# A change to a kernel

A Trainium2 kernel in raw Bass. Each change is traced through the code before it is run; then its result is given, and at the end why.

## The inputs

From the reference program:

~~~python
kernel_name = 'mk_gnn_preln_d2_gnn_r8_674d9d'
~~~

The reference program's inputs, by name, type and shape:

~~~text
x: float32 [12500, 128]
src: int32 [200000]
dst: int32 [200000]
edge_attr_16: float32 [200000, 16]
edge_attr_6: float32 [200000, 6]
L0_gnn_W_rbf: float32 [128, 6]
L0_gnn_W1: float32 [128, 128]
L0_gnn_b1: float32 [128]
L0_gnn_W2: float32 [128, 128]
L0_gnn_b2: float32 [128]
L1_gnn_W1: float32 [272, 128]
L1_gnn_b1: float32 [128]
L1_gnn_W2: float32 [128, 128]
L1_gnn_b2: float32 [128]
L1_gnn_W3: float32 [256, 128]
L1_gnn_b3: float32 [128]
L1_gnn_W4: float32 [128, 128]
L1_gnn_b4: float32 [128]
~~~

## The kernel

This version passes the check below. Parts that the changes do not touch are left out, as marked.

~~~python
from contextlib import ExitStack
import numpy as np
import concourse.bass as bass
from concourse import mybir
F32 = mybir.dt.float32
BF16 = mybir.dt.bfloat16
I32 = mybir.dt.int32
ALU = mybir.AluOpType
ACT = mybir.ActivationFunctionType
AX_X = mybir.AxisListType.X
N_NODES, N_EDGES, HID = 12500, 200000, 128
N_RBF, N_EF = 6, 16
LN_EPS = 1e-5
RSQRT_SEED, NEWTON = 0x5F3759DF, 3
P = 128
ROWS = 125
NODE_TILES = N_NODES // ROWS
BT = 4
SPLIT = ROWS // 16 * 16
BN = BT * ROWS
BLOCKS = NODE_TILES // BT
PIECES = 5
PIECE_TILES = NODE_TILES // PIECES
PIECE_BLOCKS = BLOCKS // PIECES
POOL_TILES, DVE_TILES = BT, 2 * BT
K = 8
CHUNK = K * P
FULL = N_EDGES // CHUNK
TAIL = N_EDGES - FULL * CHUNK
TAIL_K = 4
TAIL_ROWS = TAIL // TAIL_K
N_CHUNKS = FULL + 1
RING = 4
GROUPS = N_CHUNKS // RING
OCTET = 2 * RING
OCTETS = GROUPS // 2
LEAD = 2
LAST_LEAD = 2
LEFT = BLOCKS - (OCTETS - 1)
WINDOW = P - N_EF
MIN_P = FULL // 3
assert OCTETS * 2 + 1 == GROUPS and LEFT == 2
assert TAIL_K * TAIL_ROWS == TAIL and GROUPS * RING == N_CHUNKS and MIN_P * 3 == FULL
def gnn_kernel(nc, x, dst, ids, ids_tail, rbf, rbf_tail, ef, ef_tail, w_rbf_t, w1_t, b1, w2_t, b2,
               m1, mb1, m2, mb2, m3, mb3, m4, mb4, out):
    h_table = nc.dram_tensor("h_table", (N_NODES, HID), F32).ap()
    a_table = nc.dram_tensor("a_table", (N_NODES, HID), F32).ap()
    b_table = nc.dram_tensor("b_table", (N_NODES + WINDOW, HID), F32).ap()
    lo_table = nc.dram_tensor("lo_table", (1, N_CHUNKS), F32).ap()
    hi_table = nc.dram_tensor("hi_table", (1, N_CHUNKS), F32).ap()
    with ExitStack() as ctx:
        def sb(name, shape, dt=F32):
            return ctx.enter_context(nc.sbuf_tensor(name, shape, dt))
        def sem(name):
            return ctx.enter_context(nc.semaphore(name))
        def sems(name, n):
            return [sem(f"{name}{i}") for i in range(n)]
        acc = sb("acc", [P, N_NODES + WINDOW])
        node_x = sb("node_x", [ROWS, NODE_TILES * HID])
        node_h = sb("node_h", [P, NODE_TILES * HID])
        gath = sb("gath", [P, RING, K, HID])
        lhs = sb("lhs", [P, RING, CHUNK])
        onehot = sb("onehot", [P, 2, K, WINDOW])
        win_b = sb("win_b", [P, RING, HID])
        idst = sb("idst", [P, RING, 2 * K], I32)
        rel = sb("rel", [P, 2, K])
        iota_w = sb("iota_w", [P, WINDOW])
        chunk_lo = sb("chunk_lo", [P, N_CHUNKS])
        win_lo = sb("win_lo", [P, N_CHUNKS])
        base_i = sb("base_i", [1, N_CHUNKS], I32)
        hi_row = sb("hi_row", [1, N_CHUNKS])
        lo3 = sb("lo3", [MIN_P, 3])
        hi3 = sb("hi3", [MIN_P, 3])
        lo_t = sb("lo_t", [1, 1])
        hi_t = sb("hi_t", [1, 1])
        span = sb("span", [1, N_CHUNKS])
        span_max = sb("span_max", [1, 1])
        span_i = sb("span_i", [1, 1], I32)
        start_node = sb("start_node", [1, OCTET * (OCTETS + 1)])
        slack = sb("slack", [1, N_CHUNKS])
        slack_min = sb("slack_min", [1, 1])
        span_slack = sb("span_slack", [1, 1])
        early_i = sb("early_i", [1, 1], I32)
        sums = sb("sums", [P, WINDOW])
        sums2 = sb("sums2", [P, WINDOW])
        deg = sb("deg", [1, WINDOW])
        ident = sb("ident", [P, P])
        ident_h = sb("ident_h", [P, P], BF16)
        ones_h = sb("ones_h", [P, 1], BF16)
        stats = sb("stats", [ROWS, PIECE_TILES, 6])
        half_sum = sb("half_sum", [ROWS, PIECE_TILES])
        diff = sb("diff", [ROWS, PIECE_TILES])
        squares = sb("squares", [ROWS, PIECE_TILES])
        neg_mean = sb("neg_mean", [ROWS, PIECE_TILES])
        var_eps = sb("var_eps", [ROWS, PIECE_TILES])
        newton = sb("newton", [ROWS, PIECE_TILES])
        seed = sb("seed", [ROWS, PIECE_TILES], I32)
        rstd = sb("rstd", [ROWS, NODE_TILES])
        nmr = sb("nmr", [ROWS, NODE_TILES])
        w_rbf_s = sb("w_rbf_s", [N_RBF, HID])
        w1_s = sb("w1_s", [P, HID])
        w2_s = sb("w2_s", [P, HID])
        m1a_s = sb("m1a_s", [P, HID])
        m1b_s = sb("m1b_s", [P, HID])
        m2_s = sb("m2_s", [P, HID])
        m3a_s = sb("m3a_s", [P, HID])
        m3b_s = sb("m3b_s", [P, HID])
        m4_s = sb("m4_s", [P, HID])
        b1_s = sb("b1_s", [P, 1])
        mb3_s = sb("mb3_s", [P, 1])
        b2_s = sb("b2_s", [ROWS, HID])
        mb1_s = sb("mb1_s", [ROWS, HID])
        mb4_s = sb("mb4_s", [ROWS, HID])
        mb2_s = sb("mb2_s", [1, HID])
        psum = ctx.enter_context(nc.psum_tensor("psum", [P, 8, 512], F32))
        gflat = gath[:, :, :, :].rearrange("p r k f -> p (r k f)")
        dst3 = gflat[0:MIN_P, 0:3 * CHUNK].bitcast(I32).rearrange("p (k e) -> p k e", k=3)
        dst_t = gflat[0:1, 3 * CHUNK:3 * CHUNK + TAIL].bitcast(I32)
        lflat = lhs[:, :, :].rearrange("p r e -> p (r e)")
        u_buf = node_h[:, 0:BN]
        ht_buf = node_h[:, 512:512 + BN]
        h_buf = node_h[0:ROWS, 1024:1536]
        a_stage = node_h[0:ROWS, 1536:2048]
        b_stage = node_h[0:ROWS, 2048:2560]
        zeros = onehot[:, :, :, :].rearrange("p a k w -> p (a k w)")[0:WINDOW, 0:HID]
        ps_pre = psum[:, 0:2, :].rearrange("p a (k f) -> p (a k) f", f=HID)
        ps_oht = psum[:, 2, :].bitcast(BF16)
        ps_sum = psum[:, 3, 0:WINDOW]
        ps_deg = psum[0:1, 3, 256:256 + WINDOW]
        ps_proj = psum[:, 4, 0:WINDOW]
        ps_proj2 = psum[:, 5, 0:WINDOW]
        ps_w2 = psum[0:ROWS, 5, :]
        ps_t = psum[:, 5, 0:BN]
        ps_c = psum[:, 2, 0:BN]
        ps_a, ps_b = psum[0:ROWS, 6, :], psum[0:ROWS, 7, :]
        ps_w4 = psum[0:ROWS, 6, :]
        def node_tiles(ap, j0, n):
            return ap[0:ROWS, bass.ds(j0 * HID, n * HID)]
        def table_rows(t, j0, n):
            return t[bass.ds(j0 * ROWS, n * ROWS), :].rearrange("(j p) f -> p j f", p=ROWS)
        waited = {name: sem(f"waited_{name}") for name in ("dve", "pool", "sp", "act")}
        x_loaded = sems("x_loaded", PIECES)
        dst_loaded = sem("dst_loaded")
        weights_loaded = sem("weights_loaded")
        extremes_ready = sem("extremes_ready")
        extremes_stored = sem("extremes_stored")
        extremes_loaded = sem("extremes_loaded")
        span_steps = sem("span_steps")
        span_ready = sem("span_ready")
        consts_ready = sem("consts_ready")
        ident_zero = sem("ident_zero")
        ident_ready = sem("ident_ready")
        acc_zeroed = sem("acc_zeroed")
        zeros_ready = sem("zeros_ready")
# ... lines 155 to 169 left out
        window_step = sems("window_step", 2)
        window_ready = sems("window_ready", 2)
        rel_ready = sems("rel_ready", 2)
        onehot_ready = sems("onehot_ready", 2)
# ... lines 174 to 205 left out
        N_WEIGHTS = 15 + RING
        H_STORES = 32 * (PIECES + 2)
# ... lines 208 to 210 left out
        def act_blocks_done(n):
            return min(PIECE_BLOCKS * (n + 1), DVE_J0 // BT)
        from_one = [*mixed, *acc_added, *sums_copied, turned_copied, w2_done, x2_ready, ht_copied,
                    xh_ready, b_ready, c_ready, a_stored, b_stored, w4_done, y_ready]
        def done(n):
            return n + 1
        def sweeps(eng):
            eng.wait_ge(span_ready, 2)
            widest = eng.value_load(span_i[0:1, 0:1], min_val=0, max_val=N_NODES - 1)
            return widest // WINDOW + 1
        def steer(eng):
            return eng.value_load(early_i[0:1, 0:1], min_val=0, max_val=1)
        def shape_of(i, r):
            return (TAIL_K, TAIL_ROWS) if i is LAST and r == RING - 1 else (K, P)
        LAST = "last"
        def number(i):
            return GROUPS - 1 if i is LAST else i
        def following(i, r):
            if r + 1 < RING:
                return i, r + 1
            return None if i is LAST else (i + 1, 0)
        def gathered_count(i, r):
            return 16 * K * number(i) + 16 * shape_of(i, r)[0]
        block = ctx.enter_context(nc.Block())
        @block.sync
        def _(sp):
            def load_nodes(tile, table, j0, n, done):
                dram = table_rows(table, j0, n)
                on_chip = tile.rearrange("p (j f) -> p j f", f=HID)
                for lo, hi in ((0, SPLIT), (SPLIT, ROWS)):
                    sp.dma_start(on_chip[lo:hi], dram[lo:hi]).then_inc(done, 16)
            def store_nodes(table, j0, n, tile, done):
                dram = table_rows(table, j0, n)
                on_chip = tile.rearrange("p (j f) -> p j f", f=HID)
                for lo, hi in ((0, SPLIT), (SPLIT, ROWS)):
                    sp.dma_start(dram[lo:hi], on_chip[lo:hi]).then_inc(done, 16)
# ... lines 247 to 254 left out
            for tile, src in ((w_rbf_s[:, :], w_rbf_t), (w1_s[:, :], w1_t), (w2_s[:, :], w2_t),
                              (m1a_s[:, :], m1[0:HID, :]), (m1b_s[:, :], m1[HID:2 * HID, :]),
                              (m2_s[:, :], m2), (m3a_s[:, :], m3[0:HID, :]), (m3b_s[:, :], m3[HID:2 * HID, :]),
                              (m4_s[:, :], m4), (b1_s[:, :], b1), (mb3_s[:, :], mb3), (mb2_s[:, :], mb2),
                              (b2_s[:, :], b2.partition_broadcast(ROWS)), (mb1_s[:, :], mb1.partition_broadcast(ROWS)),
                              (mb4_s[:, :], mb4.partition_broadcast(ROWS))):
# ... lines 261 to 277 left out
            for ready, count, j0, n in ((dve_h_ready, 1, DVE_J0, DVE_TILES),
# ... lines 279 to 281 left out
                store_nodes(h_table, j0, n, node_tiles(node_h, j0, n), h_stored)
            n_sweeps = sweeps(sp)
            early = steer(sp)
            def load_chunk(layer, q, i, r):
                k, rows = shape_of(i, r)
# ... lines 287 to 294 left out
                else:
                    src = ef_tail if tail else ef[bass.ds(c * N_EF, N_EF), :]
                    sp.dma_start(lhs[WINDOW:P, r, 0:k * rows], src).then_inc(feats_loaded[1][r], 16)
                    sp.wait_ge(b_stored, done(32 * BLOCKS))
                    base = sp.value_load(base_i[0:1, bass.ds(c, 1)], min_val=0, max_val=N_NODES)
                    sp.dma_start(win_b[0:WINDOW, r, :], b_table[bass.ds(base, WINDOW), :]
                                 ).then_inc(feats_loaded[1][r], 16)
            def store_ab(j):
                sp.wait_ge(a_ready, j + 1)
                store_nodes(a_table, j * BT, BT, a_stage, a_stored)
                sp.wait_ge(b_ready, done(j + 1))
                store_nodes(b_table, j * BT, BT, b_stage, b_stored)
            def store_out(j):
                sp.wait_ge(y_ready, done(j + 1))
                store_nodes(out, j * BT, BT, node_tiles(node_x, j * BT, BT), out_stored)
            def edge_sweeps(layer, store_block):
                with sp.Fori(0, n_sweeps) as q:
                    sp.wait_ge(window_ready[layer], q + 1)
                    sp.sem_inc(waited["sp"], 1)
                    for s in range(2 * OCTET):
                        load_chunk(layer, q, s // RING, s % RING)
                    with sp.Fori(2, OCTETS) as p:
                        for s in range(OCTET):
                            load_chunk(layer, q, 2 * p + s // RING, s % RING)
                            if s == RING:
                                with sp.If(early > 0):
                                    store_block(p - 2)
                    for r in range(RING):
                        load_chunk(layer, q, LAST, r)
                with sp.Fori(early * (BLOCKS - LEFT - 1), BLOCKS) as j:
                    store_block(j)
            edge_sweeps(0, store_ab)
            sp.wait_ge(zeros_stored, 16)
            edge_sweeps(1, store_out)
            sp.wait_ge(out_stored, 32 * BLOCKS)
            sp.wait_ge(h_stored, H_STORES)
            sp.wait_ge(weights_loaded, 16 * N_WEIGHTS)
        @block.gpsimd
        def _(pool):
            nc.gpsimd.iota(iota_w[:, :], pattern=[[1, WINDOW]], base=0, channel_multiplier=0,
                           allow_small_or_imprecise_dtypes=True).then_inc(consts_ready, 1)
            nc.gpsimd.iota(start_node[:, :].rearrange("p (a b) -> p a b", b=OCTET),
                           pattern=[[BN, OCTETS + 1], [0, OCTET]], base=0, channel_multiplier=0,
                           allow_small_or_imprecise_dtypes=True).then_inc(consts_ready, 1)
            nc.gpsimd.memset(ones_h[:, :], 1.0).then_inc(consts_ready, 1)
            nc.gpsimd.memset(ident[:, :], 0.0).then_inc(ident_zero, 1)
            nc.gpsimd.memset(ident_h[:, :], 0.0).then_inc(ident_zero, 1)
            nc.gpsimd.memset(zeros, 0.0).then_inc(zeros_ready, 1)
            pool.wait_ge(ident_zero, 2)
            nc.gpsimd.affine_select(out=ident[:, :], in_=ident[:, :], compare_op=ALU.not_equal, fill=1.0,
                                    base=0, pattern=[[-1, P]], channel_multiplier=1).then_inc(ident_ready, 1)
            nc.gpsimd.affine_select(out=ident_h[:, :], in_=ident_h[:, :], compare_op=ALU.not_equal, fill=1.0,
                                    base=0, pattern=[[-1, P]], channel_multiplier=1).then_inc(ident_ready, 1)
            nc.gpsimd.memset(acc[:, :], 0.0).then_inc(acc_zeroed, 1)
            pool.wait_ge(norm_ready, PIECES)
            for j in range(POOL_J0, NODE_TILES):
                nc.gpsimd.tensor_scalar(node_h[0:ROWS, j * HID:(j + 1) * HID], node_x[:, j * HID:(j + 1) * HID],
                                        rstd[:, j:j + 1], nmr[:, j:j + 1], ALU.mult, ALU.add
                                        ).then_inc(pool_h_step, 1)
            pool.wait_ge(pool_h_step, POOL_TILES)
            hv = node_tiles(node_h, POOL_J0, POOL_TILES)
            nc.gpsimd.tensor_scalar(hv, hv, 0.0, None, ALU.max).then_inc(pool_h_ready, 1)
            n_sweeps = sweeps(pool)
            def gather_group(layer, table, q, i):
                for r in range(RING):
                    k, rows = shape_of(i, r)
                    pool.wait_ge(ids_loaded[layer][r], 16 * (q * GROUPS + number(i) + 1))
                    pool.sem_inc(waited["pool"], 1)
                    for t in range(k):
                        pool.indirect_dma_start(
                            out=gath[0:rows, r, t, :], out_offset=None, in_=table,
                            in_offset=bass.IndirectOffsetOnAxis(ap=idst[0:rows, r, t:t + 1], axis=0),
                        ).then_inc(gathered[layer][r], 16)
            def edge_sweeps(layer, table):
                pool.sem_inc(counted_anew[layer], 1)
                with pool.Fori(0, n_sweeps) as q:
                    with pool.Fori(0, GROUPS - 1) as i:
                        gather_group(layer, table, q, i)
                    gather_group(layer, table, q, LAST)
                    for r in range(RING):
                        pool.wait_ge(gathered[layer][r], gathered_count(LAST, r))
                    pool.wait_ge(mixed[layer], done((q + 1) * N_CHUNKS))
                    pool.sem_inc(waited["pool"], 1)
                    nc.gpsimd.inc_swdge_sem(gathered[layer], [gathered_count(LAST, r) for r in range(RING)],
                                            mode="sub")
                    pool.sem_inc(counted_anew[layer], 1)
            pool.wait_ge(h_stored, H_STORES)
            edge_sweeps(0, h_table)
            pool.wait_ge(a_stored, done(32 * BLOCKS))
            edge_sweeps(1, a_table)
        @block.scalar
        def _(act):
            for s in from_one:
                act.sem_inc(s, 1)
            def normalise(j):
                for t in range(BT):
                    col = bass.ds(j * BT + t, 1)
                    last = nc.scalar.activation(node_tiles(node_h, j * BT + t, 1), node_tiles(node_x, j * BT + t, 1),
                                                ACT.Relu, bias=nmr[:, col], scale=rstd[:, col])
                last.then_inc(h_ready, 1)
            for n in range(PIECES):
                act.wait_ge(norm_ready, n + 1)
                normalise(n * PIECE_BLOCKS)
                with act.Fori(n * PIECE_BLOCKS + 1, act_blocks_done(n)) as j:
                    normalise(j)
            n_sweeps = sweeps(act)
            early = steer(act)
            def copy_sums(layer, g):
                act.wait_ge(summed[layer], RING + g + 1)
                if layer == 1:
                    nc.scalar.copy(deg[:, :], ps_deg)
                nc.scalar.copy(sums[:, :], ps_sum).then_inc(sums_copied[layer], 1)
            def silu_block(j, layer, bias):
                act.wait_ge(w4_done if layer else w2_done, done(j))
                act.sem_inc(waited["act"], 1)
                nc.scalar.activation(u_buf, acc[:, bass.ds(j * BN, BN)], ACT.Silu, **bias
                                     ).then_inc(v_ready if layer else u_ready, 1)
            def normalise2(j):
                act.wait_ge(norm2_ready, j + 1)
                act.wait_ge(xh_ready, done(j))
                act.sem_inc(waited["act"], 1)
                for t in range(BT):
                    last = nc.scalar.activation(h_buf[:, t * HID:(t + 1) * HID], node_tiles(node_x, j * BT + t, 1),
                                                ACT.Relu, bias=nmr[:, t:t + 1], scale=rstd[:, t:t + 1])
                last.then_inc(h2_ready, 1)
            def copy_ht(j):
                act.wait_ge(ht_ready, j + 1)
                nc.scalar.copy(ht_buf, ps_t).then_inc(ht_copied, 1)
            def keep_c(j):
                act.wait_ge(c_done, j + 1)
                act.sem_inc(waited["act"], 1)
                nc.scalar.activation(acc[:, bass.ds(j * BN, BN)], ps_c, ACT.Identity, bias=mb3_s[:, 0:1]
                                     ).then_inc(c_ready, 1)
            def block_part0(s, j, q=None):
                if s == 2:
                    if q is not None:
                        act.wait_ge(acc_added[0], done(q * N_CHUNKS + OCTET * (j + 1) + LEAD))
                    silu_block(j, 0, {"bias": b1_s[:, 0:1]})
                if s == 5:
                    normalise2(j)
                    copy_ht(j)
                if s == 7:
                    keep_c(j)
            with act.Fori(0, n_sweeps) as q:
                for s in range(OCTET):
                    copy_sums(0, q * N_CHUNKS + s)
                with act.Fori(1, OCTETS) as p:
                    for s in range(OCTET):
                        copy_sums(0, q * N_CHUNKS + p * OCTET + s)
                        if s in (2, 5, 7):
                            with act.If(early > 0):
                                block_part0(s, p - 1, q)
                with act.If(early > 0):
                    act.wait_ge(acc_added[0], done(q * N_CHUNKS + OCTETS * OCTET - LAST_LEAD))
                    block_part0(2, BLOCKS - LEFT)
                for r in range(RING):
                    copy_sums(0, q * N_CHUNKS + OCTETS * OCTET + r)
                    if r == 0:
                        with act.If(early > 0):
                            block_part0(5, BLOCKS - LEFT)
                            block_part0(7, BLOCKS - LEFT)
            act.wait_ge(acc_added[0], done(n_sweeps * N_CHUNKS))
            with act.Fori(early * (BLOCKS - 1), BLOCKS) as j:
                for s in (2, 5, 7):
                    block_part0(s, j)
            def copy_turned(q, i, r):
                k, rows = shape_of(i, r)
                g = q * N_CHUNKS + RING * number(i) + r
                act.wait_ge(feats_loaded[1][r], 32 * (q * GROUPS + number(i) + 1))
                act.wait_ge(turned, g + 1)
                nc.scalar.copy(lhs[0:WINDOW, r, 0:k * rows], ps_oht[0:WINDOW, 0:k * rows]).then_inc(turned_copied, 1)
            def silu_messages(q, i, r):
                k, rows = shape_of(i, r)
                act.wait_ge(mixed[1], done(q * N_CHUNKS + RING * number(i) + r + 1))
                nc.scalar.activation(gath[0:rows, r, 0:k, :], gath[0:rows, r, 0:k, :], ACT.Silu
                                     ).then_inc(messages_ready, 1)
            def copy_projection(g):
                act.wait_ge(projected[1], g + 1)
                nc.scalar.copy(sums2[:, :], ps_proj).then_inc(projection_copied, 1)
            def step(q, i, r, first=False):
                g = q * N_CHUNKS + RING * number(i) + r
                if not first:
                    copy_projection(g - 1)
                silu_messages(q, i, r)
                if following(i, r):
                    copy_turned(q, *following(i, r))
                copy_sums(1, g)
            with act.Fori(0, n_sweeps) as q:
                copy_turned(q, 0, 0)
                for s in range(OCTET):
                    step(q, s // RING, s % RING, first=(s == 0))
                with act.Fori(1, OCTETS) as p:
                    for s in range(OCTET):
                        step(q, 2 * p + s // RING, s % RING)
                        if s == 2:
                            with act.If(early > 0):
                                act.wait_ge(acc_added[1], done(q * N_CHUNKS + OCTET * p + LEAD))
                                silu_block(p - 1, 1, {})
                with act.If(early > 0):
                    act.wait_ge(acc_added[1], done(q * N_CHUNKS + OCTETS * OCTET - LAST_LEAD))
                    silu_block(BLOCKS - LEFT, 1, {})
                for r in range(RING):
                    step(q, LAST, r)
                copy_projection((q + 1) * N_CHUNKS - 1)
            act.wait_ge(acc_added[1], done(n_sweeps * N_CHUNKS))
            with act.Fori(early * (BLOCKS - 1), BLOCKS) as j:
                silu_block(j, 1, {})
        @block.vector
        def _(dve):
            def tile_stats(j0, n):
                for t in range(n):
                    last = nc.vector.bn_stats(stats[:, t, :], node_tiles(node_x, j0 + t, 1))
                return last
            def rstd_of(n, at, step, before, ready):
                count = [before]
                def after(*instructions):
                    for ins in instructions:
                        ins.then_inc(step, 1)
                    count[0] += len(instructions)
                    dve.wait_ge(step, count[0])
                dve.wait_ge(step, before)
                mean_e, sq_e = stats[:, 0:n, 1], stats[:, 0:n, 2]
                mean_o, sq_o = stats[:, 0:n, 4], stats[:, 0:n, 5]
                hs, df, sq, nm = half_sum[:, 0:n], diff[:, 0:n], squares[:, 0:n], neg_mean[:, 0:n]
                ve, y, t = var_eps[:, 0:n], rstd[:, at:at + n], newton[:, 0:n]
                after(nc.vector.tensor_scalar(hs, mean_o, -0.5, None, ALU.mult),
                      nc.vector.tensor_tensor(df, mean_e, mean_o, ALU.subtract),
                      nc.vector.tensor_tensor(sq, sq_e, sq_o, ALU.add))
                after(nc.vector.scalar_tensor_tensor(out=nm, in0=mean_e, scalar=-0.5, in1=hs,
                                                     op0=ALU.mult, op1=ALU.add),
                      nc.vector.scalar_tensor_tensor(out=ve, in0=df, scalar=0.25, in1=df,
# ... lines 526 to 537 left out
            RSTD_STEPS = 9 + 3 * NEWTON
# ... lines 539 to 565 left out
            nc.vector.tensor_scalar(slack[:, last:N_CHUNKS], chunk_lo[0:1, last:N_CHUNKS],
                                    -float(BN * (BLOCKS - 1)), None, ALU.add).then_inc(span_steps, 1)
            nc.vector.tensor_scalar(span_slack[:, :], span_max[:, :], -1.0, float(WINDOW - 1), ALU.mult, ALU.add
                                    ).then_inc(span_steps, 1)
# ... lines 570 to 575 left out
            nc.vector.tensor_scalar(early_i[:, :], slack_min[:, :], 0.0, None, ALU.is_ge).then_inc(span_ready, 1)
            n_sweeps = sweeps(dve)
            early = steer(dve)
            def base_row(layer):
                nc.vector.tensor_scalar(base_i[:, :], win_lo[0:1, :], float(N_NODES), None, ALU.min
                                        ).then_inc(window_ready[layer], 1)
            def build_onehot(layer, q, i, r, chunks_summed):
                k, rows = shape_of(i, r)
                c = RING * number(i) + r
                dve.wait_ge(ids_loaded[layer][r], 16 * (q * GROUPS + number(i) + 1))
                nc.vector.tensor_scalar(rel[0:rows, r % 2, 0:k], idst[0:rows, r, k:2 * k],
                                        win_lo[0:rows, bass.ds(c, 1)], None, ALU.subtract).then_inc(rel_ready[layer], 1)
                dve.wait_ge(summed[layer], RING + chunks_summed)
                dve.wait_ge(rel_ready[layer], q * N_CHUNKS + c + 1)
                nc.vector.tensor_tensor(onehot[0:rows, r % 2, 0:k, :],
                                        rel[0:rows, r % 2, 0:k].unsqueeze(2).broadcast_to([rows, k, WINDOW]),
                                        iota_w[0:rows, :].unsqueeze(1).broadcast_to([rows, k, WINDOW]),
                                        ALU.is_equal).then_inc(onehot_ready[layer], 1)
            def mix(layer, q, i, r):
                k, rows = shape_of(i, r)
                g = q * N_CHUNKS + RING * number(i) + r
                dve.wait_ge(products_ready[layer], g + 1)
                dve.wait_ge(gathered[layer][r], gathered_count(i, r))
                gv = gath[0:rows, r, 0:k, :]
                nc.vector.tensor_tensor(gv, gv, ps_pre[0:rows, 0:k, :], ALU.add if layer else ALU.mult
                                        ).then_inc(mixed[layer], 1)
            def add_window(layer, q, c):
                g = q * N_CHUNKS + c
                base = dve.value_load(base_i[0:1, bass.ds(c, 1)], min_val=0, max_val=N_NODES)
                dve.wait_ge(updated if layer else projected[0], g + 1)
                dve.wait_ge(acc_added[layer], done(g))
                av = acc[:, bass.ds(base, WINDOW)]
                nc.vector.tensor_tensor(av, av, ps_proj2 if layer else ps_proj, ALU.add
                                        ).then_inc(acc_added[layer], 1)
            def take_x2(j):
                dve.wait_ge(w2_done, done(j + 1))
                xb = node_tiles(node_x, j * BT, BT)
                nc.vector.tensor_tensor(xb, xb, ps_w2, ALU.add).then_inc(x2_ready, 1)
                dve.wait_ge(x2_ready, done(j + 1))
                dve.sem_inc(waited["dve"], 1)
                tile_stats(j * BT, BT).then_inc(stats2_step, 1)
                rstd_of(BT, 0, stats2_step, j * (RSTD_STEPS + 1) + 1, norm2_ready)
            def take_residual(j):
                dve.wait_ge(h2_ready, j + 1)
                xb = node_tiles(node_x, j * BT, BT)
                nc.vector.tensor_tensor(xb, xb, h_buf, ALU.add).then_inc(xh_step, 1)
                dve.wait_ge(xh_step, j + 1)
                xv = xb.rearrange("p (j f) -> p j f", f=HID)
                nc.vector.tensor_tensor(xv, xv, mb4_s[:, :].unsqueeze(1).broadcast_to([ROWS, BT, HID]), ALU.add
                                        ).then_inc(xh_ready, 1)
            def keep_ab(j):
                dve.wait_ge(a_done, j + 1)
                dve.wait_ge(a_stored, done(32 * j))
                nc.vector.tensor_copy(a_stage, ps_a).then_inc(a_ready, 1)
                dve.wait_ge(b_done, j + 1)
                dve.wait_ge(b_stored, done(32 * j))
                nc.vector.tensor_tensor(b_stage.rearrange("p (j f) -> p j f", f=HID),
                                        ps_b.rearrange("p (j f) -> p j f", f=HID),
                                        mb1_s[:, :].unsqueeze(1).broadcast_to([ROWS, BT, HID]), ALU.add
                                        ).then_inc(b_ready, 1)
            def block_part0(s, j):
                if s == 4:
                    take_x2(j)
                if s == 6:
                    take_residual(j)
                if s == 7:
                    keep_ab(j)
            def block_part1(s, j):
                if s == 4:
                    dve.wait_ge(w4_done, done(j + 1))
                    xb = node_tiles(node_x, j * BT, BT)
                    nc.vector.tensor_tensor(xb, xb, ps_w4, ALU.add).then_inc(y_ready, 1)
            def first_windows(layer):
                nc.vector.tensor_copy(win_lo[:, :], chunk_lo[:, :]).then_inc(window_step[layer], 1)
                dve.wait_ge(window_step[layer], 1)
                base_row(layer)
            def edge_sweeps(layer, block_part, parts, last_parts):
                def step(q, i, r, first=False):
                    c = RING * number(i) + r
                    mix(layer, q, i, r)
                    if following(i, r):
                        build_onehot(layer, q, *following(i, r), q * N_CHUNKS + c)
                    if not first:
                        add_window(layer, q, c - 1)
                with dve.Fori(0, n_sweeps) as q:
                    dve.wait_ge(window_ready[layer], q + 1)
                    dve.wait_ge(counted_anew[layer], q + 1)
                    build_onehot(layer, q, 0, 0, q * N_CHUNKS)
                    for s in range(OCTET):
                        step(q, s // RING, s % RING, first=(s == 0))
                    with dve.Fori(1, OCTETS) as p:
                        for s in range(OCTET):
                            step(q, 2 * p + s // RING, s % RING)
                            if s in parts:
                                with dve.If(early > 0):
                                    block_part(s, p - 1)
                    for r in range(RING):
                        if r in last_parts:
                            with dve.If(early > 0):
                                for s in last_parts[r]:
                                    block_part(s, BLOCKS - LEFT)
                        step(q, LAST, r)
                    add_window(layer, q, N_CHUNKS - 1)
                    dve.wait_ge(acc_added[layer], done((q + 1) * N_CHUNKS))
                    nc.vector.tensor_scalar(win_lo[:, :], win_lo[:, :], float(WINDOW), None, ALU.add
                                            ).then_inc(window_step[layer], 1)
                    dve.wait_ge(window_step[layer], q + 2)
                    base_row(layer)
                with dve.Fori(early * (BLOCKS - 1), BLOCKS) as j:
                    for s in parts:
                        block_part(s, j)
            first_windows(0)
            dve.wait_ge(weights_loaded, 16 * N_WEIGHTS)
            for n in range(PIECES):
                dve.wait_ge(h_ready, act_blocks_done(n))
                if n == PIECES - 1:
                    dve.wait_ge(pool_h_ready, 1)
                    dve.wait_ge(dve_h_ready, 1)
                xv = node_tiles(node_x, n * PIECE_TILES, PIECE_TILES).rearrange("p (j f) -> p j f", f=HID)
                nc.vector.tensor_tensor(xv, xv, b2_s[:, :].unsqueeze(1).broadcast_to([ROWS, PIECE_TILES, HID]),
                                        ALU.add).then_inc(bias_added, 1)
            dve.wait_ge(acc_zeroed, 1)
            dve.wait_ge(zeros_stored, 16)
            dve.wait_ge(bias_added, PIECES)
            edge_sweeps(0, block_part0, (4, 6, 7), {0: (4,), 1: (6,), 2: (7,)})
            dve.wait_ge(c_ready, done(BLOCKS))
            first_windows(1)
            edge_sweeps(1, block_part1, (4,), {1: (4,)})
        @block.tensor
        def _(pe):
            pe.wait_ge(weights_loaded, 16 * N_WEIGHTS)
            pe.wait_ge(consts_ready, 3)
            pe.wait_ge(ident_ready, 2)
            for layer in range(2):
                pe.sem_inc(summed[layer], RING)
            n_sweeps = sweeps(pe)
            early = steer(pe)
            def turn(q, i, r):
                k, rows = shape_of(i, r)
                g = q * N_CHUNKS + RING * number(i) + r
                pe.wait_ge(turned_copied, done(g))
                pe.wait_ge(onehot_ready[1], g + 1)
                oh = onehot[0:rows, r % 2, 0:k, :].bitcast(BF16)
                for t in range(k):
                    last = nc.tensor.transpose(ps_oht[0:WINDOW, t * rows:(t + 1) * rows],
                                               oh[:, t, 1:2 * WINDOW:2], ident_h[0:rows, 0:rows])
                last.then_inc(turned, 1)
            def products(layer, q, i, r):
                k, rows = shape_of(i, r)
                g = q * N_CHUNKS + RING * number(i) + r
                pe.wait_ge(mixed[layer], done(g))
                if layer == 0:
                    pe.wait_ge(feats_loaded[0][r], 16 * (q * GROUPS + number(i) + 1))
                else:
                    pe.wait_ge(turned_copied, done(g + 1))
                for t in range(k):
                    if layer == 0:
                        last = nc.tensor.matmul(ps_pre[0:rows, t, :], lhs[0:N_RBF, r, t * rows:(t + 1) * rows],
                                                w_rbf_s[:, :], start=True, stop=True)
                    else:
                        last = nc.tensor.matmul(ps_pre[0:rows, t, :], lhs[:, r, t * rows:(t + 1) * rows],
                                                win_b[:, r, :], start=True, stop=True)
                last.then_inc(products_ready[layer], 1)
            def sum_messages(layer, q, i, r):
                k, rows = shape_of(i, r)
                g = q * N_CHUNKS + RING * number(i) + r
                pe.wait_ge(sums_copied[layer], done(g))
                pe.wait_ge(onehot_ready[layer], g + 1)
                if layer:
                    pe.wait_ge(messages_ready, g + 1)
                else:
                    pe.wait_ge(mixed[0], done(g + 1))
                for t in range(k):
                    last = nc.tensor.matmul(ps_sum, gath[0:rows, r, t, :], onehot[0:rows, r % 2, t, :],
                                            start=(t == 0), stop=(t == k - 1))
                if layer == 1:
                    oh = onehot[0:rows, r % 2, 0:k, :].bitcast(BF16)
                    for t in range(k):
                        last = nc.tensor.matmul(ps_deg, ones_h[0:rows, :], oh[:, t, 1:2 * WINDOW:2],
                                                 start=(t == 0), stop=(t == k - 1))
                last.then_inc(summed[layer], 1)
            def project(layer, g):
                pe.wait_ge(sums_copied[layer], done(g + 1))
                pe.wait_ge(acc_added[layer], done(g))
                if layer == 0:
                    nc.tensor.matmul(ps_proj, w1_s[:, :], sums[:, :], start=True, stop=True).then_inc(projected[0], 1)
                    return
                nc.tensor.matmul(ps_proj, m2_s[:, :], sums[:, :], start=True, stop=False)
                nc.tensor.matmul(ps_proj, mb2_s[:, :], deg[:, :], start=False, stop=True).then_inc(projected[1], 1)
                pe.wait_ge(projection_copied, g + 1)
                nc.tensor.matmul(ps_proj2, m3b_s[:, :], sums2[:, :], start=True, stop=True).then_inc(updated, 1)
            def block_product(j, into, weights, finished):
                for t in range(BT):
                    last = nc.tensor.matmul(into[:, t * HID:(t + 1) * HID], u_buf[:, t * ROWS:(t + 1) * ROWS],
                                            weights, start=True, stop=True)
                last.then_inc(finished, 1)
            def turn_h(j):
                pe.wait_ge(x2_ready, done(j + 1))
                pe.wait_ge(h2_ready, j + 1)
                for t in range(BT):
                    last = nc.tensor.transpose(ps_t[:, t * ROWS:(t + 1) * ROWS], h_buf[:, t * HID:(t + 1) * HID],
                                               ident[0:ROWS, 0:ROWS])
                last.then_inc(ht_ready, 1)
            def times_w1_w3(j):
                pe.wait_ge(ht_copied, done(j + 1))
                pe.wait_ge(b_ready, done(j))
                for into, weights, finished in ((ps_a, m1a_s, a_done), (ps_b, m1b_s, b_done)):
                    for t in range(BT):
                        last = nc.tensor.matmul(into[:, t * HID:(t + 1) * HID], ht_buf[:, t * ROWS:(t + 1) * ROWS],
                                                weights[:, :], start=True, stop=True)
                    last.then_inc(finished, 1)
                pe.wait_ge(c_ready, done(j))
                nc.tensor.matmul(ps_c, m3a_s[:, :], ht_buf, start=True, stop=True).then_inc(c_done, 1)
            def block_part0(s, j):
                if s == 3:
                    pe.wait_ge(u_ready, j + 1)
                    pe.wait_ge(ht_copied, done(j))
                    block_product(j, ps_w2, w2_s[:, :], w2_done)
                if s == 5:
                    turn_h(j)
                if s == 6:
                    times_w1_w3(j)
            def block_part1(s, j):
                if s == 3:
                    pe.wait_ge(v_ready, j + 1)
                    pe.wait_ge(y_ready, done(j))
                    block_product(j, ps_w4, m4_s[:, :], w4_done)
            def edge_sweeps(layer, block_part, parts, last_parts):
                def step(q, i, r, first=False):
                    if not first:
                        project(layer, q * N_CHUNKS + RING * number(i) + r - 1)
                    if layer and following(i, r):
                        turn(q, *following(i, r))
                    sum_messages(layer, q, i, r)
                    if following(i, r):
                        products(layer, q, *following(i, r))
                with pe.Fori(0, n_sweeps) as q:
                    if layer:
                        turn(q, 0, 0)
                    products(layer, q, 0, 0)
                    for s in range(OCTET):
                        step(q, s // RING, s % RING, first=(s == 0))
                    with pe.Fori(1, OCTETS) as p:
                        for s in range(OCTET):
                            step(q, 2 * p + s // RING, s % RING)
                            if s in parts:
                                with pe.If(early > 0):
                                    block_part(s, p - 1)
                    for r in range(RING):
                        if r in last_parts:
                            with pe.If(early > 0):
                                for s in last_parts[r]:
                                    block_part(s, BLOCKS - LEFT)
                        step(q, LAST, r)
                    project(layer, (q + 1) * N_CHUNKS - 1)
                with pe.Fori(early * (BLOCKS - 1), BLOCKS) as j:
                    for s in parts:
                        block_part(s, j)
            edge_sweeps(0, block_part0, (3, 5, 6), {0: (3,), 1: (5, 6)})
            edge_sweeps(1, block_part1, (3,), {0: (3,)})
def kernel(**inputs):
    import concourse.bacc as _bacc
    from concourse.bass_utils import run_bass_kernel_spmd as _run
    a = {k: np.asarray(v) for k, v in inputs.items()}
    full = FULL * CHUNK
    def by_chunk(v):
        return v[:full].reshape(FULL * P, K), v[full:].reshape(TAIL_ROWS, TAIL_K)
    def features(v):
        n = v.shape[1]
        body = v[:full].reshape(FULL, P, K, n).transpose(0, 3, 2, 1).reshape(FULL * n, CHUNK)
        tail = v[full:].reshape(TAIL_ROWS, TAIL_K, n).transpose(2, 1, 0).reshape(n, TAIL)
        return body, tail
    (src, src_tail), (dst, dst_tail) = by_chunk(a["src"]), by_chunk(a["dst"])
    rbf, rbf_tail = features(a["edge_attr_6"])
    ef, ef_tail = features(a["edge_attr_16"])
    laid = {
        "x": a["x"], "dst": a["dst"],
        "ids": np.concatenate([src, dst], axis=1), "ids_tail": np.concatenate([src_tail, dst_tail], axis=1),
        "rbf": rbf, "rbf_tail": rbf_tail, "ef": ef, "ef_tail": ef_tail,
        "w_rbf_t": a["L0_gnn_W_rbf"].T, "w1_t": a["L0_gnn_W1"].T, "b1": a["L0_gnn_b1"][:, None],
        "w2_t": a["L0_gnn_W2"].T, "b2": a["L0_gnn_b2"][None, :],
        "m1": a["L1_gnn_W1"], "mb1": a["L1_gnn_b1"][None, :], "m2": a["L1_gnn_W2"], "mb2": a["L1_gnn_b2"][None, :],
        "m3": a["L1_gnn_W3"], "mb3": a["L1_gnn_b3"][:, None], "m4": a["L1_gnn_W4"], "mb4": a["L1_gnn_b4"][None, :],
    }
    nc = _bacc.Bacc("TRN2", target_bir_lowering=False, num_devices=1)
    arrays, args = {}, []
    for name, v in laid.items():
        v = np.ascontiguousarray(v)
        arrays[f"in_{name}"] = v
        args.append(nc.dram_tensor(f"in_{name}", v.shape, mybir.dt.from_np(v.dtype), kind="ExternalInput").ap())
    out = nc.dram_tensor("out_0", (N_NODES, HID), F32, kind="ExternalOutput").ap()
    gnn_kernel(nc, *args, out)
    r = _run(nc, [arrays], core_ids=[0])
    return r.results[0]["out_0"]
~~~

## The check

Each version is built for the chip and then run in the instruction-level simulator with its race detector on. The run must end, and the outputs must be finite and agree with the reference within bounds. A version can fail by a data race, a semaphore race, a deadlock, NaN or inf, wrong values, a read of memory that it has not written, or a refusal by the build. The simulator fills memory that was never written with NaN and refuses most reads of bytes that still belong to an earlier tile.

## Change 1, to the kernel above

~~~diff
--- before.py
+++ after.py
@@ -81,6 +81,7 @@
         slack_min = sb("slack_min", [1, 1])
         span_slack = sb("span_slack", [1, 1])
         early_i = sb("early_i", [1, 1], I32)
+        warm = sb("warm", [1, 1])
         sums = sb("sums", [P, WINDOW])
         sums2 = sb("sums2", [P, WINDOW])
         deg = sb("deg", [1, WINDOW])
@@ -449,10 +450,11 @@
                     block_part0(2, BLOCKS - LEFT)
                 for r in range(RING):
                     copy_sums(0, q * N_CHUNKS + OCTETS * OCTET + r)
-                    if r == 0:
-                        with act.If(early > 0):
-                            block_part0(5, BLOCKS - LEFT)
-                            block_part0(7, BLOCKS - LEFT)
+                    for last_r, s in ((0, 5), (2, 7)):
+                        if r == last_r:
+                            with act.If(early > 0):
+                                block_part0(s, BLOCKS - LEFT)
+            nc.scalar.activation(warm[:, :], b1_s[0:1, 0:1], ACT.Silu)
             act.wait_ge(acc_added[0], done(n_sweeps * N_CHUNKS))
             with act.Fori(early * (BLOCKS - 1), BLOCKS) as j:
                 for s in (2, 5, 7):
@@ -670,17 +672,21 @@
                                 with dve.If(early > 0):
                                     block_part(s, p - 1)
                     for r in range(RING):
+                        step(q, LAST, r)
                         if r in last_parts:
                             with dve.If(early > 0):
                                 for s in last_parts[r]:
                                     block_part(s, BLOCKS - LEFT)
-                        step(q, LAST, r)
                     add_window(layer, q, N_CHUNKS - 1)
                     dve.wait_ge(acc_added[layer], done((q + 1) * N_CHUNKS))
                     nc.vector.tensor_scalar(win_lo[:, :], win_lo[:, :], float(WINDOW), None, ALU.add
                                             ).then_inc(window_step[layer], 1)
                     dve.wait_ge(window_step[layer], q + 2)
                     base_row(layer)
+                if layer == 0:
+                    dve.wait_ge(window_ready[0], n_sweeps + 1)
+                    dve.sem_inc(waited["dve"], 1)
+                    first_windows(1)
                 with dve.Fori(early * (BLOCKS - 1), BLOCKS) as j:
                     for s in parts:
                         block_part(s, j)
@@ -697,9 +703,8 @@
             dve.wait_ge(acc_zeroed, 1)
             dve.wait_ge(zeros_stored, 16)
             dve.wait_ge(bias_added, PIECES)
-            edge_sweeps(0, block_part0, (4, 6, 7), {0: (4,), 1: (6,), 2: (7,)})
+            edge_sweeps(0, block_part0, (4, 6, 7), {0: (4,), 1: (6, 7)})
             dve.wait_ge(c_ready, done(BLOCKS))
-            first_windows(1)
             edge_sweeps(1, block_part1, (4,), {1: (4,)})
         @block.tensor
         def _(pe):
@@ -776,7 +781,7 @@
                     last = nc.tensor.transpose(ps_t[:, t * ROWS:(t + 1) * ROWS], h_buf[:, t * HID:(t + 1) * HID],
                                                ident[0:ROWS, 0:ROWS])
                 last.then_inc(ht_ready, 1)
-            def times_w1_w3(j):
+            def times_w1(j):
                 pe.wait_ge(ht_copied, done(j + 1))
                 pe.wait_ge(b_ready, done(j))
                 for into, weights, finished in ((ps_a, m1a_s, a_done), (ps_b, m1b_s, b_done)):
@@ -784,6 +789,7 @@
                         last = nc.tensor.matmul(into[:, t * HID:(t + 1) * HID], ht_buf[:, t * ROWS:(t + 1) * ROWS],
                                                 weights[:, :], start=True, stop=True)
                     last.then_inc(finished, 1)
+            def times_w3(j):
                 pe.wait_ge(c_ready, done(j))
                 nc.tensor.matmul(ps_c, m3a_s[:, :], ht_buf, start=True, stop=True).then_inc(c_done, 1)
             def block_part0(s, j):
@@ -794,7 +800,9 @@
                 if s == 5:
                     turn_h(j)
                 if s == 6:
-                    times_w1_w3(j)
+                    times_w1(j)
+                if s == 7:
+                    times_w3(j)
             def block_part1(s, j):
                 if s == 3:
                     pe.wait_ge(v_ready, j + 1)
@@ -831,7 +839,7 @@
                 with pe.Fori(early * (BLOCKS - 1), BLOCKS) as j:
                     for s in parts:
                         block_part(s, j)
-            edge_sweeps(0, block_part0, (3, 5, 6), {0: (3,), 1: (5, 6)})
+            edge_sweeps(0, block_part0, (3, 5, 6, 7), {0: (3,), 1: (5, 6), 3: (7,)})
             edge_sweeps(1, block_part1, (3,), {0: (3,)})
 def kernel(**inputs):
     import concourse.bacc as _bacc
~~~

### Trace

1. The hunks, in order.
- Hunk 1: new SBUF tensor `warm` [1, 1], fp32.
- Hunk 2 (ACT): `keep_c(23)` moves from r = 0 to r = 2 of the LAST group. A new Silu writes `warm` from `b1_s[0:1, 0:1]`.
- Hunk 3 (DVE): the last parts run after `step(q, LAST, r)`. `first_windows(1)` moves before the trailing block loop, behind `window_ready[0] >= n_sweeps + 1`; touches `win_lo`, `base_i`, `window_step[1]`, `window_ready[1]`.
- Hunk 4 (DVE): `keep_ab(23)` moves to r = 1; `first_windows(1)` leaves its place after `c_ready`.
- Hunks 5 to 8 (PE): `times_w1_w3` splits; `times_w3` (`ps_c`, bank 2, reads `ht_buf`) becomes part 7, and r = 3 in LAST.

2. Numbers. FULL = 195, N_CHUNKS = 196, GROUPS = 49, OCTETS = 24, BLOCKS = 25, LEFT = 2. The octet loop runs p = 1..23 for blocks 0..22, block 23 sits in the LAST group (chunks 192..195), block 24 in the trailing loop when `early` = 1.

3. `warm`. It is written once and never read. `b1_s` is loaded by SP under `weights_loaded`. Is that load ordered before the Silu? ACT has passed `act.wait_ge(summed[layer], RING + g + 1)`, and PE raises those counts only after `pe.wait_ge(weights_loaded, 16 * N_WEIGHTS)`. Both operands are fp32 SBUF on partition 0, legal for ACT. Its ACT neighbours, `copy_sums` and `silu_block(24)`, touch neither tensor.

4. Moved `first_windows(1)`: the writes. The copy into `win_lo` and `base_row(1)` follow the last `base_row(0)`, which reads `win_lo` and writes `base_i`. `window_ready[0]` counts 1 from `first_windows(0)` plus one per sweep, so `n_sweeps + 1` is reached at completion of the last `base_row(0)`. The new wait orders both same-engine hazards.

5. Moved `first_windows(1)`: the readers. DVE's `value_load(base_i...)` in `add_window(0, ...)` is finished before that point in its own stream, and layer 1 reads follow `dve.wait_ge(window_ready[layer], q + 1)`. SP's printed `value_load(base_i...)` is in the branch that raises `feats_loaded[1]`, behind `window_ready[1]` and `sp.wait_ge(b_stored, done(32 * BLOCKS))`. SP can now enter layer 1 earlier only after its own trailing `store_ab(24)` is issued, which waits on `b_ready >= 26`. The top of `load_chunk` is left out and is not guessed at.

6. Does layer 1 still respect `acc`? `dve.wait_ge(c_ready, done(BLOCKS))` stays before `edge_sweeps(1, ...)`, so no `add_window(1)` precedes `keep_c(24)`. PE's `turn` writes bank 2 after `onehot_ready[1]`, raised by DVE after that same wait, which closes `ps_oht` against `ps_c`.

7. PE part 7 in the octet loop: deadlock? For block j, PE runs `times_w3(j)` after step s = 7, chunk c7 = 8p + 7. ACT runs `copy_sums(c7)`, then `keep_c(j)` waiting `c_done >= j + 1`. PE's step s = 7 needs `mixed >= done(c7 + 1)`, from DVE's `mix` at s = 7, ahead of `keep_ab(j)`. `times_w3(j)` needs `c_ready >= done(j)`: 1 for j = 0 (the seed in `from_one`), 12 for j = 11, 23 for j = 22, each raised by `keep_c(j - 1)` one octet before. No wait points forward.

8. `ht_buf` read later: overwritten too early? `times_w3(j)` reads it after `times_w1(j)`, which waited `ht_copied >= done(j + 1)`. The next writer, `copy_ht(j + 1)`, comes in ACT's stream after `keep_c(j)` and its wait on `c_done >= j + 1`, raised at completion of that matmul. For j = 23, `keep_c(23)` at r = 2 precedes `copy_ht(24)` in the trailing loop.

9. LAST group by hand, `early` = 1, q = 0.
- ACT: `silu_block(23)`, raising `u_ready` to 24.
- PE r = 0: `block_product(23)` into bank 5 (`ht_copied >= 24` met), then project(191), sum(192), products(193).
- DVE r = 0: mix(192), onehot(193), add_window(191), then `take_x2(23)` waiting `w2_done >= 25`.
- ACT r = 0: copy_sums(192), `normalise2(23)` on `norm2_ready >= 24`, `copy_ht(23)`.
- PE r = 1: `turn_h(23)` on `x2_ready >= 25` and `h2_ready >= 24`, `times_w1(23)` on `ht_copied >= 25`, `b_ready >= 24`; then project(192), sum(193).
- DVE r = 1: mix(193) needs only products(193); add_window(192) needs project(192), issued after `times_w1(23)`, whose inputs come from DVE r = 0 and ACT r = 0. Then `take_residual(23)` and `keep_ab(23)`.
Each wait is met by earlier work.

10. `keep_ab(23)` waits `a_stored >= done(736)` and `b_stored` alike, the stores of blocks 0..22. SP stores blocks 0..21 in its loop (p - 2), and block 22 in the trailing loop from `BLOCKS - LEFT - 1` = 22, after issuing the four LAST loads. Can those loads hang on DVE, now blocked one step earlier? Slot r last held chunk 188 + r, and DVE has completed steps through 193 and PE sum(192) by then, so every use of chunks 188..191 is over. The waits themselves are in the left-out lines. DVE blocks nothing that frees those slots.

11. r = 2 and 3. PE r = 2 runs project(193), sum(194) after DVE's mix(194), products(195). ACT runs copy_sums(194), then `keep_c(23)` waits `c_done >= 24`. PE r = 3 issues `times_w3(23)` before its step, needing `c_ready >= 24` from `keep_c(22)`. Then project(194) needs `sums_copied >= done(195)`, raised before ACT blocked. sum(195) feeds copy_sums(195). The chain resolves.

12. `keep_c(23)` writes `acc[:, 11500:12000]` later than before. Do LAST windows overlap it? The slack line subtracts `BN * (BLOCKS - 1)` = 12000 from `chunk_lo` for the last chunks, and `early_i` is `slack_min >= 0`; the slice bound `last` is left out. As printed, early mode has those windows starting at 12000 or above, outside block 23.

13. PSUM banks. Bank 2 in layer 0 has PE's `ps_c` write and ACT's read, ordered by `c_done` and `c_ready`. Bank 5: `take_x2`'s read precedes `turn_h` through `x2_ready`. Banks 6 and 7: `times_w1(24)` waits `b_ready >= 25`, raised by the last instruction of `keep_ab(23)`; that wait is unchanged. In layer 1 DVE's `block_part1(4, 23)` only moves after step r = 1, and `ps_w4` for block 24 waits `y_ready >= done(24)`.

14. Trailing loop, also for `early` = 0 with j = 0..24. PE runs parts 3, 5, 6, 7 in the same instruction order as the unsplit function. DVE's new wait depends on its own `base_row(0)` alone.

15. Weighing. No cycle and no unordered access showed in the printed lines; every semaphore keeps its single incrementing stream and its totals. The riskiest new access is the early rewrite of `win_lo` and `base_i`, closed by `dve.wait_ge(window_ready[0], n_sweeps + 1)`; next comes the later read of `ht_buf`, closed by `act.wait_ge(c_done, j + 1)`. The version is expected to pass.

Verdict before the run: it passes the check (chance of passing: 85 in 100).

### Result

The version passed the check.

## Why change 1 passed

A near version failed with a data race:

~~~text
RaceCondition: Single-core race (core 0)
WRITE(win_lo) without proper synchronization with prior op READ(win_lo) which is DVE instruction #1682, but this WRITE is only synchronized with DVE instructions through #1681.
Prior Instruction I-4183 : DVE TensorScalarPtr wait:S[window_step0]>=R[DVE_tmp_4180] out=[dt.int32@base_i_set:[[196, 1], [1, 196]]] in=[dt.float32@win_lo_set:[[196, 1], [1, 196]], 12500] op0=AluOpType.min reverse0=False op1=AluOpType.bypass reverse1=False apply_transpose=False is_tensor_scalar_addr=False is_scalar_tensor_tensor=False is_tensor_tensor_scan=False negate_second_output=False  update:S[window_ready0]++1
[cut]
~~~

From that version to this one:

~~~diff
--- before.py
+++ after.py
@@ -685,4 +685,6 @@
                     base_row(layer)
                 if layer == 0:
+                    dve.wait_ge(window_ready[0], n_sweeps + 1)
+                    dve.sem_inc(waited["dve"], 1)
                     first_windows(1)
                 with dve.Fori(early * (BLOCKS - 1), BLOCKS) as j:
~~~

The weakest point was the moved `first_windows(1)`. Its `tensor_copy(win_lo[:, :], chunk_lo[:, :])` now directly follows the last `base_row(0)`, which reads `win_lo`. `window_ready[0]` rises once in `first_windows(0)` and once per sweep. So `dve.wait_ge(window_ready[0], n_sweeps + 1)` is met only by the last `base_row(0)`.

The near version lacks that wait. Its prior read, I-4183, is `base_row(0)`: a min with 12500 from `win_lo` into `base_i` that raises `window_ready0`. The write is not printed, but the added wait cured the race, and the first write of `win_lo` after that wait is that copy. The #1681 it is synchronized through is likely the `WINDOW` add, covered by `window_step[0]`.

The deciding rule comes from the message: a DVE write over bytes that an earlier DVE compute instruction reads needs a wait that covers that read, or an explicit drain, in between. The Trainium skill's "VectorE: DVE Perf Modes" measures stale data only for a same-engine read after write. It does not say whether this write after read harms the chip, and that case was not run.

In the kernel before the change the same copy stood behind `dve.wait_ge(c_ready, done(BLOCKS))`. That count depends on `norm2_ready` from `take_x2(24)`, which DVE issues after `base_row(0)`. The wait alone, without `dve.sem_inc(waited["dve"], 1)`, was not run.

The trace in hindsight. Step 4 decided it. False steps, none changing the outcome:
- Step 3, neighbours "touch neither tensor": `silu_block(j, 0, ...)` reads `b1_s[:, 0:1]`, a harmless second read.
- Step 9, "needs only products(193)": `mix` also waits on `gathered[layer][r]`.
- Step 10, "blocked one step earlier": `keep_ab(23)` ran before step r = 2 and now runs after step r = 1, the same place.
- Step 15, "keeps its single incrementing stream and its totals": `waited["dve"]` gains 1, and many of the semaphores in `from_one` never had a single stream, since ACT seeds them and others, such as DVE for `mixed`, raise them.

Steps 3 (the `weights_loaded` increments), 5, 10 and 12 rested on left-out lines. The pass settles them only in the simulator, for the `early` value these inputs give; the other value was not run.

To carry over. When a DVE instruction is moved ahead of the wait that used to precede it, list the earlier DVE readers and writers of its output. Then check that a semaphore count reached only at or after the last one's completion is waited on before the moved write, or that an explicit drain stands between.
